# A change to a kernel

A Trainium2 kernel in raw Bass. Each change is traced through the code before it is run; then its result is given, and at the end why.

## The inputs

From the reference program:

~~~python
kernel_name = 'mk_flamingo_gated_d1_seqx_r4_973ce6'
~~~

The reference program's inputs, by name, type and shape:

~~~text
x: float32 [32, 256, 256]
ctx_1024: float32 [32, 256, 256]
g_xattn: float32 [1]
g_ffn: float32 [1]
L0_xattn_Wq: float32 [256, 256]
L0_xattn_bq: float32 [256]
L0_xattn_Wk: float32 [256, 256]
L0_xattn_bk: float32 [256]
L0_xattn_Wv: float32 [256, 256]
L0_xattn_bv: float32 [256]
L0_xattn_Wo: float32 [256, 256]
L0_xattn_bo: float32 [256]
L0_ffn_kernel: bfloat16 [256, 256]
L0_ffn_input_scale: float32 [1]
L0_ffn_kernel_scale: float32 [1]
L0_ffn_bias: bfloat16 [256]
~~~

## The kernel

This version passes the check below. Parts that the changes do not touch are left out, as marked.

~~~python
from contextlib import ExitStack
import concourse.bass as bass
from concourse import mybir
ALU = mybir.AluOpType
ACT = mybir.ActivationFunctionType
AX = mybir.AxisListType
BF16 = mybir.dt.bfloat16
F32 = mybir.dt.float32
I32 = mybir.dt.int32
P = 128
NB = 32
TOK = 256
E = 256
D = 16
NJ = E // D
EC = E // P
TT = TOK // P
TOPK = 64
GH = 8
GT = 2 * GH
RING = 4
OPS = 3
MASKS = 4
PARTS = 3
SPLITS = 96
EPS = 1e-5
BIG = 3.0e38
DROP = 2.0 ** 100
# ... lines 29 to 42 stand in the diff
def head_of(g, n):
    return 4 * (n % 4) + 2 * g + n // 4
# ... lines 45 to 50 left out
def build(nc, x, ctx_in, g_x, g_f, Wq, bq, Wk, bk, Wv, bv, Wo, bo, fk, s_in, s_k, fb, out):
    with ExitStack() as stack:
        def sb(name, shape, dt=F32):
            return stack.enter_context(nc.sbuf_tensor(name, shape, dt))
        def ps(name, shape, dt=F32):
            return stack.enter_context(nc.psum_tensor(name, shape, dt))
        def sem(name):
# ... lines 58 to 64 stand in the diff
        split = [sb(f"split{k}", [P, 3, EC, TOK], BF16) for k in range(2)]
        rest = sb("rest", [P, EC, TOK])
        rows = sb("rows", [SPLITS, NJ, TOK], BF16)
        qs = [sb(f"qs{u}", [SPLITS + PARTS, NJ, NJ, D], BF16) for u in range(OPS)]
        ks = [sb(f"ks{u}", [SPLITS + PARTS, NJ, NJ, D], BF16) for u in range(OPS)]
        v_aug = [sb(f"v_aug{p}", [P, 2 * NJ, 2 * D]) for p in range(2)]
        score_sb = sb("score_sb", [P, RING, GT, TOK])
        mx = sb("mx", [P, RING, GT])
# ... lines 73 to 78 left out
        X = [sb(f"X{k}", [P, 2, GT]) for k in range(2)]
        A = [sb(f"A{k}", [P, 2, GT]) for k in range(2)]
        B = [sb(f"B{k}", [P, 2, GT]) for k in range(2)]
        AB = sb("AB", [P, 2, GT])
        count = [sb(f"count{k}", [P, GT]) for k in range(2)]
        aim = sb("aim", [P, GT])
        newton = sb("newton", [P, GT])
# ... lines 86 to 88 left out
        above = sb("above", [P, 2, GT], I32)
        below = sb("below", [P, 2, GT], I32)
# ... lines 91 to 99 stand in the diff
        following = sb("following", [P, GT, 1 + WINDOW])
        ranks = sb("ranks", [P, WINDOW])
        place = sb("place", [P, GT, WINDOW])
        pick = sb("pick", [P, GT, WINDOW])
        pick65 = sb("pick65", [P, GT, WINDOW])
        s64 = sb("s64", [P, GT])
        s65 = sb("s65", [P, GT])
        unsure_b = sb("unsure_b", [P, GT])
        unsure_f = sb("unsure_f", [1, GT + 1])
        unsure_i = sb("unsure_i", [1, 1], I32)
        numbers = sb("numbers", [1, GT])
# ... lines 111 to 116 stand in the diff
        unfit = sb("unfit", [P, MASKS, 2, TOK], BF16)
        pT_sb = sb("pT_sb", [P, 2, 2 * TOK])
        o_sb = sb("o_sb", [P, NJ, 4 * D])
        attT = sb("attT", [P, EC, TOK])
# ... lines 121 to 147 left out
        ident = sb("ident", [P, P])
# ... lines 149 to 156 left out
        nanrow = sb("nanrow", [P, TT])
        ps_s = ps("ps_s", [P, 2, 512])
        ps_e = ps("ps_e", [P, 2, 512])
        ps_o = ps("ps_o", [P, 512])
# ... lines 161 to 166 stand in the diff
        s_small = sem("small_loaded")
        s_wps = sem("weight_in_psum")
        s_wev = sem("weight_evacuated")
        s_id = sem("constants_ready")
# ... lines 171 to 178 left out
        s_xn = [sem(f"normalised{k}") for k in range(2)]
        s_sp = sem("split_steps")
        s_ft = sem("front_transposed")
        s_fe = sem("front_evacuated")
        s_fp = sem("projection_in_psum")
        s_pe = sem("projection_evacuated")
# ... lines 185 to 187 left out
        s_od = sem("mixed_in_dram")
        s_t0 = sem("thresholds_started")
# ... lines 190 to 196 stand in the diff
        s_load = sem("unsure_counts_ready")
        s_qm = sem("queries_moved")
# ... lines 199 to 239 left out
        def carry(eng):
            eng.sem_inc(s_carrier, 1)
# ... lines 242 to 246 left out
        V_MOVES = NJ * 16
        M_MOVES = 4 * PARTS * 16
        q_scr = nc.dram_tensor("q_scr", (3, E, TOK), BF16).ap()
        k_scr = nc.dram_tensor("k_scr", (3, E, TOK), BF16).ap()
# ... lines 251 to 257 stand in the diff
            return ap[bass.ds(b, 1)].rearrange("b p t e -> p (b t) e")
        def schedule(eng, batch):
            for b in range(4):
                batch(b, b % 2, b % OPS, lambda d, b=b: 0 <= b + d < NB)
            with eng.Fori(4, NB - 4, 2 * OPS) as start:
                i = nc.s_assert_within(start, 4, NB - 4 - 2 * OPS,
                                       skip_runtime_bounds_check_because="the loop's last start is one stride below its end")
                for k in range(2 * OPS):
                    batch(i + k, k % 2, (4 + k) % OPS, lambda d: True)
            for b in range(NB - 4, NB):
                batch(b, b % 2, b % OPS, lambda d, b=b: 0 <= b + d < NB)
        block = stack.enter_context(nc.Block())
# ... lines 270 to 276 stand in the diff
                carry(sp)
                sp.dma_start(ctx_sb[:], one(ctx_dram, b)).then_inc(s_ctx, 16)
            def move_operands(b):
                for k, (scr, levels, stored, moved) in enumerate(((q_scr, Q_LEVELS, s_qd, s_qm),
# ... lines 281 to 392 left out
        def _(pool):
            nc.gpsimd.memset(ident[:], 0.0).then_inc(s_id, 1)
            pool.wait_ge(s_id, 1)
            nc.gpsimd.affine_select(out=ident[:], in_=ident[:], compare_op=ALU.not_equal, fill=1.0, base=0,
                                    pattern=[[-1, P]], channel_multiplier=1).then_inc(s_id, 1)
            pool.wait_ge(s_id, 2)
            nc.gpsimd.tensor_copy(identb[:], ident[:]).then_inc(s_id, 1)
            nc.gpsimd.tensor_scalar(dropb[:], ident[:], -DROP, None, ALU.mult).then_inc(s_id, 1)
            for u in range(OPS):
                pool.wait_ge(s_id, 4 + u)
                nc.gpsimd.memset(ks[u][SPLITS:SPLITS + PARTS], -1.0).then_inc(s_id, 1)
            pool.wait_ge(s_id, 4 + OPS)
# ... lines 405 to 415 stand in the diff
                nc.gpsimd.memset(ranks[:, r:r + 1], float(TOPK - r)).then_inc(s_id, 1)
            with nc.allow_non_contiguous_dma(reason="small vectors"):
                for k, v in enumerate((bq, bk, bv)):
                    pool.dma_start(b_col[:, k, :], v.rearrange("(c p) -> p c", p=P)).then_inc(s_small, 16)
                pool.dma_start(bv_row[:], bv.rearrange("(o n) -> o n", o=1)).then_inc(s_small, 16)
                for dst, v in ((bo_row, bo), (fb_row, fb)):
                    pool.dma_start(dst[:], v.rearrange("(o n) -> o n", o=1).to_broadcast([P, E])).then_inc(s_small, 16)
                for k, v in enumerate((g_x, g_f)):
                    pool.dma_start(gates[:, k:k + 1], v.rearrange("(o n) -> o n", o=1).to_broadcast([P, 1])).then_inc(s_small, 16)
                for k, v in enumerate((s_in, s_k)):
                    pool.dma_start(scl[:, k:k + 1], v.rearrange("(o n) -> o n", o=1).to_broadcast([P, 1])).then_inc(s_small, 16)
                pool.dma_start(fk_sb[:], fk.rearrange("(c p) n -> p c n", p=P)).then_inc(s_small, 16)
            pool.wait_ge(s_id, CONSTANTS)
            def layernorm(b, k, src, dst):
# ... lines 430 to 438 left out
                nc.gpsimd.tensor_scalar(nmr[k][:], nmr[k][:], -1.0, None, ALU.mult).then_inc(s_ln[k], 1)
# ... lines 440 to 444 left out
                ins.then_inc(s_xn[k], 1)
            def front_layernorm(b):
                pool.wait_ge(s_ft, at(b))
                layernorm(b, 0, x_in, xn_sb)
            def split_operands(b):
                for k in range(2):
# ... lines 451 to 456 stand in the diff
                    base = 10 * b + 5 * k
                    hi, mid, lo = (split[k][:, lev] for lev in range(3))
                    nc.gpsimd.tensor_copy(hi, proj[k][:]).then_inc(s_sp, 1)
                    pool.wait_ge(s_sp, base + 1)
                    nc.gpsimd.tensor_tensor(rest[:], proj[k][:], hi, ALU.subtract).then_inc(s_sp, 1)
                    pool.wait_ge(s_sp, base + 2)
                    carry(pool)
                    nc.gpsimd.tensor_copy(mid, rest[:]).then_inc(s_sp, 1)
                    pool.wait_ge(s_sp, base + 3)
                    nc.gpsimd.tensor_tensor(rest[:], rest[:], mid, ALU.subtract).then_inc(s_sp, 1)
                    pool.wait_ge(s_sp, base + 4)
# ... lines 468 to 473 stand in the diff
                pool.wait_ge(s_T, at(16 * (b - OPS + 1)))
                carry(pool)
                nc.gpsimd.tensor_copy((qs, ks)[k][u][0:SPLITS].rearrange("d h j t -> d j h t"),
                                      rows[:].rearrange("d j (h t) -> d j h t", t=D)).then_inc((s_qh, s_kh)[k], 1)
            def gather_maxima(b, p):
                pool.wait_ge(s_copied, 16 * b + 16)
                carry(pool)
                nc.gpsimd.tensor_copy(top[:].rearrange("p (a g j) -> p g a j", a=4, j=2),
                                      mx[:, 2 * p:2 * p + 2, :].rearrange("p s (c a j) -> p (s c) a j", c=2, j=2)).then_inc(s_top, 1)
            def split_maxima(b):
# ... lines 484 to 493 left out
                nc.gpsimd.tensor_tensor(top_rest[:], top_rest[:], parts[:, 1, :], ALU.subtract).then_inc(s_pk, 1)
# ... lines 495 to 497 left out
            def normalise_attention(b, p):
# ... lines 499 to 502 left out
                pool.wait_ge(s_rb, 16 * EC * (b + 1))
                pool.wait_ge(s_Om, O_MOVES * (b + 1))
                nc.gpsimd.tensor_tensor(attT[:], attT[:], recT[:], ALU.mult).then_inc(s_norm, 1)
            def second_layernorm(b, p):
# ... lines 507 to 514 stand in the diff
                nc.gpsimd.tensor_tensor(xq_sb[:], ysum_sb, magic_sb[:], ALU.subtract).then_inc(s_q, 1)
# ... lines 516 to 523 left out
            front_layernorm(2)
# ... lines 525 to 531 stand in the diff
                if has(2):
                    split_operands(b + 2)
                    operands_by_head(b + 2, (u + 2) % OPS, 0)
                if has(-2):
                    second_layernorm(b - 2, p)
                if has(2):
                    operands_by_head(b + 2, (u + 2) % OPS, 1)
                if has(3):
# ... lines 540 to 550 stand in the diff
            for k in range(4):
                pe.wait_ge(s_w, 16 * (k + 1))
                pe.wait_ge(s_wev, at(k))
                for ic in range(EC):
                    for oc in range(EC):
                        ins = nc.tensor.transpose(ps_a[:, ic * E + oc * P:ic * E + oc * P + P],
# ... lines 557 to 564 stand in the diff
                for dst, src in ((ps_a, xn_sb), (ps_b, ctx_sb)):
                    for c in range(EC):
                        for t in range(TT):
# ... lines 568 to 576 stand in the diff
                        ins = nc.tensor.matmul(dst[:, oc * TOK:(oc + 1) * TOK], wT[k][:, ic, oc * P:oc * P + P],
                                               src[:, ic, :], start=(ic == 0), stop=(ic == EC - 1))
                ins.then_inc(s_fp, 1)
            def project_values(b):
                pe.wait_ge(s_pe, 2 * b + 1)
                for t in range(TT):
                    for ic in range(EC):
                        nc.tensor.matmul(ps_a[:, t * E:(t + 1) * E], cT[:, ic, t * P:(t + 1) * P], wT[2][:, ic, :],
# ... lines 585 to 590 stand in the diff
                if g == 0 and n == 0:
# ... lines 592 to 654 left out
            def sum_unsure(i, updated, fed):
                pe.wait_ge(s_x1, at(updated))
                pe.wait_ge(s_f, at(fed))
# ... lines 658 to 671 stand in the diff
                if h:
# ... lines 673 to 676 left out
            def batch(b, p, u, has):
                for g in range(2):
# ... lines 679 to 682 left out
                    for n in range(GH):
                        if has(1) and (g, n) != (1, GH - 1):
                            scores(b + 1, (u + 1) % OPS, *divmod(GH * g + n + 1, GH))
                        if has(2) and (g, n) == (1, GH - 1):
                            scores(b + 2, (u + 2) % OPS, 0, 0)
                        if mixes:
                            mix_stage(mb, mp, mu, mg, n, has(-1))
# ... lines 690 to 706 stand in the diff
            for n in range(GH):
# ... lines 708 to 725 left out
        def _(act):
            for k in range(4):
                act.wait_ge(s_wps, k + 1)
                nc.scalar.copy(wT[k][:].rearrange("p c e -> p (c e)"), ps_a[:]).then_inc(s_wev, 1)
            act.wait_ge(s_small, 16 * 11)
            nc.scalar.activation(tg[:], gates[:], ACT.Tanh).then_inc(s_tanh, 1)
            def evacuate_front(b):
                act.wait_ge(s_ft, b + 1)
                act.wait_ge(s_fp, at(2 * b))
                act.wait_ge(s_fv, at(b))
                nc.scalar.copy(xT[:].rearrange("p c t -> p (c t)"), ps_a[:]).then_inc(s_fe, 1)
                nc.scalar.copy(cT[:].rearrange("p c t -> p (c t)"), ps_b[:]).then_inc(s_fe, 1)
# ... lines 738 to 743 stand in the diff
                                               bias=b_col[:, k, c:c + 1], scale=(D ** -0.5 if k == 0 else 1.0))
                ins.then_inc(s_pe, 1)
            def evacuate_values(b):
                act.wait_ge(s_fv, b + 1)
                act.wait_ge(s_vd, at(16 * b))
                nc.scalar.copy(proj[2][:].rearrange("p t e -> p (t e)"), ps_a[:]).then_inc(s_pv, 1)
# ... lines 750 to 759 stand in the diff
                act.wait_ge(s_T, at(H - MASKS + 1))
                for jh in range(2):
                    t = 2 * n + jh
                    ins = nc.scalar.activation(unfit[:, n % MASKS, jh, :], score_sb[:, slot, t, :], ACT.Relu, scale=-1.0,
                                               bias=thr[:, slot, t:t + 1])
# ... lines 765 to 800 left out
            def batch(b, p, u, has):
                for g in range(2):
                    mb, mp, mu, mg = (b - 1, 1 - p, (u - 1) % OPS, 1) if g == 0 else (b, p, u, 0)
                    mixes = g == 1 or has(-1)
                    guided = g == 0 or has(1)
# ... lines 806 to 812 stand in the diff
                            if has(1) and (g, n) == (0, 2):
# ... lines 814 to 820 left out
                            if has(-3) and (g, n) == (0, 5):
# ... lines 822 to 827 stand in the diff
            LAST = (NB - 1) % OPS
            for n in range(GH):
# ... lines 830 to 843 left out
        def _(dve):
            def moments(b, k, src):
                dve.wait_ge(s_xn[k], at(b))
                for t in range(TT):
                    nc.vector.bn_stats(stat6[k][:, t, :], src[:, t, :]).then_inc(s_bn[k], 1)
                dve.wait_ge(s_bn[k], at(TT * b + TT))
# ... lines 850 to 853 left out
            def front_moments(b):
# ... lines 855 to 860 stand in the diff
            dve.wait_ge(s_tanh, 1)
            nc.vector.tensor_scalar(bo_row[:], bo_row[:], tg[:, 0:1], None, ALU.mult).then_inc(s_init, 1)
# ... lines 863 to 882 left out
            nc.vector.tensor_tensor(kq_sb[:], y_sb[:], magic_sb[:], ALU.add).then_inc(s_kq, 1)
            dve.wait_ge(s_kq, 1)
            def copy_scores(i, slot, n, jh):
                H = GH * i + n
                if jh == 0:
                    dve.wait_ge(s_S, H + 1)
                    dve.wait_ge(s_P, at(H - RING * GH + 1))
                t = 2 * n + jh
# ... lines 891 to 928 stand in the diff
                nc.vector.copy_predicated(lo_side[:], above[:], x[:])
                nc.vector.copy_predicated(hi_side[:], below[:], x[:])
                nc.vector.tensor_tensor(newton[:], newton[:], x[:, 0, :], ALU.add)
                if r:
                    nc.vector.tensor_scalar(far_f[:], square[:], (WINDOW - 1) ** 2 + 0.5, None, ALU.is_gt)
                nc.vector.tensor_scalar(far[:], square[:], (WINDOW - 1) ** 2 + 0.5, None, ALU.is_gt).then_inc(s_upd, 1)
# ... lines 935 to 937 left out
                if r == 0:
                    ins.then_inc(s_thr, 1)
# ... lines 940 to 950 left out
                nc.vector.tensor_tensor(chord[:], chord[:], product[:], ALU.mult).then_inc(s_upd, 1)
                yield
                dve.wait_ge(s_upd, 6)
                nc.vector.tensor_tensor(chord[:], lo_side[:, 0, :], chord[:], ALU.subtract).then_inc(s_upd, 1)
# ... lines 955 to 957 left out
                if r < GUIDES - 1:
                    ins.then_inc(s_thr, 1)
                    dve.sem_clear(s_upd)
                else:
                    ins.then_inc(s_upd, 1)
# ... lines 963 to 1008 stand in the diff
                by_token = "p (j t) -> p t j"
                nc.vector.tensor_scalar(thr[:, slot, bass.ds(t, 1)], thr[:, slot, bass.ds(t, 1)], 0.0, -0.5,
                                        ALU.mult, ALU.add)
                nc.vector.tensor_copy(rest_of.rearrange("p (t j) -> p t j", t=D), s.rearrange(by_token, t=D)).then_inc(s_step, 1)
# ... lines 1013 to 1018 left out
                nc.vector.tensor_scalar(s.rearrange(by_token, t=D), rest_of.rearrange("p (t j) -> p t j", t=D),
                                        -BIG / 2, -1.0, ALU.is_gt, ALU.mult).then_inc(s_step, 1)
                dve.wait_ge(s_step, 2 * ROUNDS + 2)
                dve.sem_clear(s_step)
            def read_unsure(i):
                dve.wait_ge(s_fsum, i + 1)
                carry(dve)
                nc.vector.tensor_scalar(unsure_f[:, 0:GT], ps_x[0:1, 0:GT], 0.0, None, ALU.add, ALU.add,
                                        accum_out=unsure_f[:, GT:GT + 1]).then_inc(s_load, 1)
# ... lines 1028 to 1031 left out
            def settle(i, slot):
# ... lines 1033 to 1035 left out
                with dve.If(total > 0):
# ... lines 1037 to 1041 left out
                    step(nc.vector.tensor_scalar(marked[:, 0:GT], unsure_f[:, 0:GT], 0.0, None, ALU.is_gt, ALU.add,
                                                 accum_out=marked[:, GT:GT + 1]))
# ... lines 1044 to 1050 left out
                    tiles = dve.value_load(listed_i[0:1, GT:GT + 1], min_val=1, max_val=GT)
# ... lines 1052 to 1072 left out
            def prepare_rounding(b, masked_free):
                dve.wait_ge(s_xn[1], b + 1)
                dve.wait_ge(s_q, at(b))
                nc.vector.tensor_scalar(y_sb[:], xb_sb[:], rscl[:, 0:1], None, ALU.mult).then_inc(s_y, 1)
                dve.wait_ge(s_y, b + 1)
                exponent(magic_sb[:], y_sb[:]).then_inc(s_yb, 1)
                dve.wait_ge(s_yb, b + 1)
                magic(magic_sb[:]).then_inc(s_mg, 1)
                dve.wait_ge(s_fin, masked_free)
                magnitude(yabs_sb, y_sb[:]).then_inc(s_nan, 1)
                dve.wait_ge(s_nan, 5 * b + 1)
                nc.vector.tensor_reduce(rowmax[:], yabs_sb, AX.X, ALU.max).then_inc(s_nan, 1)
                dve.wait_ge(s_nan, 5 * b + 2)
                nc.vector.tensor_scalar(nanrow[:], rowmax[:], 464.0, 3.0e38, ALU.is_gt, ALU.mult).then_inc(s_nan, 1)
                dve.wait_ge(s_nan, 5 * b + 3)
                nc.vector.tensor_scalar(nanrow[:], nanrow[:], 3.0e38, None, ALU.mult).then_inc(s_nan, 1)
                dve.wait_ge(s_nan, 5 * b + 4)
                nc.vector.tensor_tensor(rowmax[:], nanrow[:], nanrow[:], ALU.subtract).then_inc(s_nan, 1)
            def finish(b, p, masked_free):
                dve.wait_ge(s_f, b + 1)
                dve.wait_ge(s_fin, masked_free)
                dve.wait_ge(s_nan, 5 * b + 5)
                for t in range(TT):
                    ins = nc.vector.scalar_tensor_tensor(fbias_sb[:, t, :], f_sb[:, t, :], rowmax[:, t:t + 1], fb_row[:],
                                                         ALU.add, ALU.add)
                ins.then_inc(s_fb, 1)
                dve.wait_ge(s_fb, b + 1)
                nc.vector.scalar_tensor_tensor(x_res[p][:], fbias_sb, tg[:, 1:2], x_res[p][:],
                                               ALU.mult, ALU.add).then_inc(s_res, 1)
# ... lines 1102 to 1121 stand in the diff
                    slot = 2 * p + g
                    ahead = (slot + 1) % RING
                    fresh = (slot + 2) % RING
# ... lines 1125 to 1151 stand in the diff
                        next(steps, None)
                        for jh in range(2):
                            next(ending, None)
# ... lines 1155 to 1162 stand in the diff
                        for _ in steps:
                            pass
# ... lines 1165 to 1176 stand in the diff
            schedule(dve, batch)
            read_unsure(2 * NB - 1)
            convert_unsure(2 * NB - 1)
            settle(2 * NB - 1, RING - 1)
            dve.wait_ge(s_fin, FINAL * 2 * NB)
# ... lines 1182 to 1209 left out
~~~

## The check

Each version is built for the chip and then run in the instruction-level simulator with its race detector on. The run must end, and the outputs must be finite and agree with the reference within bounds. A version can fail by a data race, a semaphore race, a deadlock, NaN or inf, wrong values, a read of memory that it has not written, or a refusal by the build. The simulator fills memory that was never written with NaN and refuses most reads of bytes that still belong to an earlier tile.

## Change 1, to the kernel above

~~~diff
--- before.py
+++ after.py
@@ -29,14 +29,19 @@
 Q_LEVELS = (0, 0, 1, 1, 0, 2)
 K_LEVELS = (0, 1, 0, 1, 2, 0)
 ROUNDS = TOPK // 8
-GUIDES = 4
-ACT_TILES = 15
+GUIDES = 3
 AIM = 60.5
 WINDOW = 8
-START = 0.25
-SLOPE = 0.0040 / 2
+START = 0.6745
+SLOPE = 0.0115 / 2
+ROOT_BITS = 532487669.0
 NO_POINT = 1000.0
-QUARTER = GT // GUIDES
+WIDE = ((0, 1, 2, 3), (6, 7, 8, 9), (12, 13, 14, 15))
+NARROW = ((4, 5), (10, 11), ())
+HEADS = ((0, 1, 2), (3, 4, 5), (6, 7))
+QUARTER = 4
+FINAL_BEFORE = (0, 14, 27)
+FINAL = 45
 MASK_LAG, MIX_LAG = 2, 4
 def at(count):
     return max(count, 0) if isinstance(count, int) else count
@@ -58,7 +63,7 @@
             return stack.enter_context(nc.semaphore(name))
         x_in = sb("x_in", [P, TT, E])
         ctx_sb = sb("ctx_sb", [P, TT, E])
-        xn_sb = sb("xn_sb", [P, TT, E])
+        xn_sb = x_in
         xT = sb("xT", [P, EC, TOK])
         cT = sb("cT", [P, EC, TOK])
         proj = [sb(f"proj{k}", [P, EC, TOK]) for k in range(3)]
@@ -91,9 +96,7 @@
         far = sb("far", [P, GT], I32)
         far_f = sb("far_f", [P, GT])
         both = sb("both", [P, GT], I32)
-        minus_twos = sb("minus_twos", [P, 1])
-        act_junk = sb("act_junk", [P, ACT_TILES, TOK], mybir.dt.int8)
-        dve_junk = sb("dve_junk", [P, GT - ACT_TILES, TOK], BF16)
+        act_junk = sb("act_junk", [P, GT, TOK], mybir.dt.int8)
         masked = sb("masked", [P, QUARTER, TOK])
         work = masked[:, 0:2, :]
         final_count = sb("final_count", [P, GT])
@@ -111,6 +114,15 @@
         marked = sb("marked", [1, GT + 1])
         listed = sb("listed", [1, GT])
         listed_i = sb("listed_i", [1, GT + 1], I32)
+        gauss_sq = place[:].bitcast(BF16)
+        gauss_mean = sb("gauss_mean", [P, GT])
+        variance = sb("variance", [P, GT])
+        spread = [sb(f"spread{k}", [P, GT]) for k in range(2)]
+        pick_dims = sb("pick_dims", [P, D])
+        key_sums = sb("key_sums", [P, 2, EC, NJ])
+        key_stats = sb("key_stats", [D, 2 * NJ])
+        key_var = sb("key_var", [D, NJ])
+        gauss_w = sb("gauss_w", [D, NJ, D + 1], BF16)
         ones_c = sb("ones_c", [P, 1])
         ones_r = sb("ones_r", [1, P])
         bv_row = sb("bv_row", [1, E])
@@ -161,6 +173,7 @@
         ps_a = ps("ps_a", [P, 512])
         ps_b = ps("ps_b", [P, 512])
         ps_x = ps("ps_x", [P, 512])
+        ps_mom = ps_b[0:D, 0:2 * NJ]
         ps_xb = ps_x[:, 0:TOK].bitcast(BF16)
         s_carrier = sem("register_waits_carried")
         s_w = sem("weights_loaded")
@@ -190,7 +203,17 @@
         s_upd = sem("update_steps")
         s_thr = sem("thresholds_moved")
         s_cnt = sem("counted_by_scalar")
-        s_dcnt = sem("counted_by_vector")
+        s_fc = sem("final_counts_ready")
+        s_sq = sem("keys_squared")
+        s_ks = sem("key_sums_taken")
+        s_pd = sem("dimension_selector_steps")
+        s_mom = sem("key_moments_in_psum")
+        s_mo = sem("key_moments_evacuated")
+        s_wd = sem("key_spread_steps")
+        s_W = sem("gauss_weights_ready")
+        s_gs = sem("gauss_in_psum")
+        s_ge = sem("gauss_evacuated")
+        s_st = sem("start_steps")
         s_fin = sem("final_steps")
         s_flag = sem("unsure_rows_known")
         s_fsum = sem("unsure_rows_summed")
@@ -251,7 +274,7 @@
         v_scr = nc.dram_tensor("v_scr", (TOK, E), F32).ap()
         o_scr = nc.dram_tensor("o_scr", (2 * D, NJ, TOK), F32).ap()
         r_scr = nc.dram_tensor("r_scr", (NJ, TOK), F32).ap()
-        CONSTANTS = 36 + OPS
+        CONSTANTS = 34 + OPS
         def one_run(ap):
             return ap.rearrange("j (a k) -> (j a) k", k=NJ * TOK // P)
         def one(ap, b):
@@ -270,7 +293,7 @@
         @block.sync
         def _(sp):
             def load_front(b):
-                sp.wait_ge(s_xn[0], at(b))
+                sp.wait_ge(s_ft, at(b))
                 carry(sp)
                 sp.dma_start(x_in[:], one(x_dram, b)).then_inc(s_x, 16)
                 sp.wait_ge(s_ft, at(b))
@@ -405,11 +428,9 @@
             for p in range(2):
                 nc.gpsimd.memset(v_aug[p][:, :, D:2 * D], 1.0).then_inc(s_id, 1)
             nc.gpsimd.memset(half_c[:], -0.5).then_inc(s_id, 1)
-            nc.gpsimd.memset(minus_twos[:], -2.0).then_inc(s_id, 1)
             nc.gpsimd.memset(ones_c[:], 1.0).then_inc(s_id, 1)
             nc.gpsimd.memset(ones_r[:], 1.0).then_inc(s_id, 1)
-            nc.gpsimd.memset(aim[:, 0:ACT_TILES], TOK - 2 * AIM).then_inc(s_id, 1)
-            nc.gpsimd.memset(aim[:, ACT_TILES:GT], -2 * AIM).then_inc(s_id, 1)
+            nc.gpsimd.memset(aim[:], TOK - 2 * AIM).then_inc(s_id, 1)
             for t in range(GT):
                 nc.gpsimd.memset(numbers[:, t:t + 1], float(t + 1)).then_inc(s_id, 1)
             for r in range(WINDOW):
@@ -451,6 +472,8 @@
                     if k == 0:
                         pool.wait_ge(s_q, at(b - 4))
                         carry(pool)
+                        pool.wait_ge(s_ks, at(b))
+                        carry(pool)
                     pool.wait_ge((s_qm, s_km)[k], at(QK_MOVES * b))
                     pool.wait_ge(s_pe, at(2 * b + 1 + k))
                     carry(pool)
@@ -468,6 +491,8 @@
                     carry(pool)
                     nc.gpsimd.tensor_copy(lo, rest[:]).then_inc(s_sp, 1)
                     pool.wait_ge(s_sp, base + 5)
+                    carry(pool)
+                nc.gpsimd.tensor_tensor(rest[:], proj[1][:], proj[1][:], ALU.mult).then_inc(s_sq, 1)
             def operands_by_head(b, u, k):
                 pool.wait_ge((s_qm, s_km)[k], QK_MOVES * (b + 1))
                 carry(pool)
@@ -507,8 +532,10 @@
                 pool.wait_ge(s_y, at(b))
                 carry(pool)
                 layernorm(b, 1, x_res[p], xb_sb)
-            def round_tokens(b):
+            def round_tokens(b, squared):
                 pool.wait_ge(s_mg, b + 1)
+                pool.wait_ge(s_ks, squared)
+                carry(pool)
                 nc.gpsimd.tensor_tensor(ysum_sb, y_sb[:], magic_sb[:], ALU.add).then_inc(s_add, 1)
                 pool.wait_ge(s_add, b + 1)
                 pool.wait_ge(s_qt, at(b))
@@ -525,7 +552,7 @@
             def batch(b, p, u, has):
                 gather_maxima(b, p)
                 if has(-3):
-                    round_tokens(b - 3)
+                    round_tokens(b - 3, b + 2 if has(1) else NB)
                 split_maxima(b)
                 if has(-2):
                     normalise_attention(b - 2, p)
@@ -540,11 +567,11 @@
                     front_layernorm(b + 3)
             pool.wait_ge(s_init, 3)
             schedule(pool, batch)
-            round_tokens(NB - 3)
+            round_tokens(NB - 3, NB)
             for b in (NB - 2, NB - 1):
                 normalise_attention(b, b % 2)
                 second_layernorm(b, b % 2)
-                round_tokens(b)
+                round_tokens(b, NB)
         @block.tensor
         def _(pe):
             pe.wait_ge(s_id, CONSTANTS)
@@ -557,8 +584,9 @@
                                                   w_raw[:, oc, ic * P:ic * P + P], ident[:])
                 ins.then_inc(s_wps, 1)
             pe.wait_ge(s_wev, 4)
-            def front_transposes(b):
+            def front_transposes(b, taken):
                 pe.wait_ge(s_xn[0], b + 1)
+                pe.wait_ge(s_mo, taken)
                 pe.wait_ge(s_ctx, 16 * b + 16)
                 pe.wait_ge(s_pv, at(b))
                 pe.wait_ge(s_pe, at(2 * b))
@@ -568,9 +596,11 @@
                             ins = nc.tensor.transpose(dst[:, c * TOK + t * P:c * TOK + t * P + P],
                                                       src[:, t, c * P:c * P + P], ident[:])
                 ins.then_inc(s_ft, 1)
-            def project(b, k):
+            def project(b, k, estimated):
                 if k == 0:
                     pe.wait_ge(s_fe, 2 * b + 2)
+                else:
+                    pe.wait_ge(s_ge, estimated)
                 dst, src = ((ps_a, xT), (ps_b, cT))[k]
                 for oc in range(EC):
                     for ic in range(EC):
@@ -585,6 +615,25 @@
                                          start=(ic == 0), stop=False)
                     ins = nc.tensor.matmul(ps_a[:, t * E:(t + 1) * E], ones_r[:], bv_row[:], start=False, stop=True)
                 ins.then_inc(s_fv, 1)
+            def key_moments(b):
+                pe.wait_ge(s_ks, b + 1)
+                pe.wait_ge(s_ge, at(2 * b - 2))
+                for c in range(EC):
+                    ins = nc.tensor.matmul(ps_mom, pick_dims[:], key_sums[:, :, c, :], start=(c == 0), stop=(c == EC - 1))
+                ins.then_inc(s_mom, 1)
+            def gauss(b, u, g, evacuated, projected):
+                pe.wait_ge(s_W, b + 1)
+                pe.wait_ge(s_fe, evacuated)
+                pe.wait_ge(s_pe, projected)
+                pe.wait_ge(s_ge, 2 * b + g)
+                for n in range(GH):
+                    h = head_of(g, n)
+                    for jh in range(2):
+                        t = 2 * n + jh
+                        ins = nc.tensor.matmul(ps_b[:, (D + 1) * t:(D + 1) * (t + 1)],
+                                               qs[u][0:D, h, 8 * jh:8 * jh + 8, :].rearrange("d j t -> d (j t)"),
+                                               gauss_w[:, h, :], start=True, stop=True)
+                ins.then_inc(s_gs, 1)
             def scores(b, u, g, n):
                 H = 16 * b + GH * g + n
                 h = head_of(g, n)
@@ -658,14 +707,20 @@
                 pe.wait_ge(s_flag, i + 1)
                 nc.tensor.matmul(ps_x[0:1, 0:GT], ones_c[:], unsure_b[:], start=True, stop=True).then_inc(s_fsum, 1)
             for b in range(2):
-                front_transposes(b)
-                project(b, 0)
-                project(b, 1)
+                front_transposes(b, 0)
+                project(b, 0, 0)
+                project(b, 1, 0)
                 if b == 0:
                     project_values(0)
+            pe.wait_ge(s_pd, 2)
+            pe.wait_ge(s_pe, 4)
+            key_moments(0)
             for g in range(2):
                 for n in range(GH):
                     scores(0, 0, g, n)
+                pe.wait_ge(s_mo, 1)
+                gauss(0, 0, g, 4, 4)
+            key_moments(1)
             scores(1, 1, 0, 0)
             def mix_stage(b, p, u, g, n, before):
                 h = earlier(b, p, u, g, n, MASK_LAG, before)
@@ -690,17 +745,22 @@
                         if has(1) and (g, n) == (0, 0):
                             project_values(b + 1)
                         if has(2) and (g, n) == (0, 2):
-                            front_transposes(b + 2)
+                            front_transposes(b + 2, b + 2)
                         if has(2) and (g, n) == (0, 4):
-                            project(b + 2, 0)
+                            project(b + 2, 0, 0)
                         if has(2) and (g, n) == (0, 6):
-                            project(b + 2, 1)
+                            project(b + 2, 1, 2 * b + 3)
                         if has(-3) and (g, n) == (0, 3):
                             ffn_transposes(b - 3, 2 * b)
                         if has(-3) and (g, n) == (0, 5):
                             ffn_matmul(b - 3)
                         if has(-2) and (g, n) == (1, 2):
                             out_project(b - 2, 2 * b + 1)
+                        if has(1) and n == 5:
+                            gauss(b + 1, (u + 1) % OPS, g, 2 * b + 6 if has(2) else 2 * NB,
+                                  2 * b + 4 + 2 * g if has(2) else 2 * NB)
+                        if has(2) and (g, n) == (1, 7):
+                            key_moments(b + 2)
             schedule(pe, batch)
             sum_unsure(2 * NB - 1, NB - 2, NB - 3)
             LAST = (NB - 1) % OPS
@@ -738,6 +798,8 @@
             def evacuate_projection(b, k):
                 act.wait_ge(s_fp, 2 * b + k + 1)
                 act.wait_ge(s_sp, at(10 * (b - 1) + 5 + 5 * k))
+                if k == 1:
+                    act.wait_ge(s_ks, at(b))
                 src = (ps_a, ps_b)[k]
                 for c in range(EC):
                     ins = nc.scalar.activation(proj[k][:, c, :], src[:, c * TOK:(c + 1) * TOK], ACT.Identity,
@@ -750,10 +812,28 @@
             def guide_counts(i, slot, r):
                 act.wait_ge(s_cnt, at(GUIDES * i + r))
                 act.wait_ge(s_thr, GUIDES * i + r + 1)
-                for t in range(ACT_TILES):
+                for t in range(GT):
                     ins = nc.scalar.activation(act_junk[:, t, :], score_sb[:, slot, t, :], ACT.Sign, scale=-1.0,
                                                bias=X[slot % 2][:, 0, t:t + 1], accum_out=count[slot % 2][:, t:t + 1])
                 ins.then_inc(s_cnt, 1)
+            def evacuate_moments(b):
+                act.wait_ge(s_mom, b + 1)
+                act.wait_ge(s_W, at(b))
+                nc.scalar.copy(key_stats[:], ps_mom).then_inc(s_mo, 1)
+            def evacuate_gauss(i):
+                act.wait_ge(s_gs, i + 1)
+                act.wait_ge(s_st, at(3 * i))
+                act.wait_ge(s_fin, at(FINAL * (i - 2)))
+                both = ps_b[:, 0:(D + 1) * GT].rearrange("p (t d) -> p t d", d=D + 1)
+                nc.scalar.activation(gauss_sq, both[:, :, 0:D], ACT.Square)
+                nc.scalar.copy(gauss_mean[:], both[:, :, D]).then_inc(s_ge, 1)
+            def final_counts(i, slot, r, counted):
+                act.wait_ge(s_fin, FINAL * i + 1)
+                act.wait_ge(s_cnt, counted)
+                for t in NARROW[r]:
+                    ins = nc.scalar.activation(act_junk[:, t, :], score_sb[:, slot, t, :], ACT.Sign, scale=-1.0,
+                                               bias=X[slot % 2][:, 0, t:t + 1], accum_out=final_count[:, t:t + 1])
+                ins.then_inc(s_fc, 1)
             def masks_of(i, slot, n):
                 H = GH * i + n
                 act.wait_ge(s_sel, i + 1)
@@ -806,7 +886,13 @@
                     for r in range(GUIDES):
                         if guided:
                             guide_counts(2 * b + g + 1, (2 * p + g + 1) % RING, r)
-                        for n in (2 * r, 2 * r + 1):
+                        if NARROW[r]:
+                            final_counts(2 * b + g, 2 * p + g, r, GUIDES * (2 * b + g + 1) + (r + 1 if guided else 0))
+                        if has(1) and (g, r) == (0, 0):
+                            evacuate_moments(b + 1)
+                        if has(1) and r == GUIDES - 1:
+                            evacuate_gauss(2 * (b + 1) + g)
+                        for n in HEADS[r]:
                             if mixes:
                                 masks_of(2 * mb + mg, 2 * mp + mg, n)
                                 mixing(mb, mp, mu, mg, n, has(-1))
@@ -822,6 +908,9 @@
                                 evacuate_quantised(b - 3)
                             if has(-3) and (g, n) == (0, 7):
                                 evacuate_ffn(b - 3)
+            evacuate_moments(0)
+            for g in range(2):
+                evacuate_gauss(g)
             for r in range(GUIDES):
                 guide_counts(0, 0, r)
             schedule(act, batch)
@@ -855,6 +944,10 @@
                 dve.wait_ge(s_x, 16 * (b + 1))
                 moments(b, 0, x_in)
             front_moments(0)
+            dve.wait_ge(s_id, CONSTANTS)
+            nc.vector.tensor_reduce(pick_dims[:], ident[:].rearrange("p (k d) -> p d k", d=D), AX.X, ALU.add).then_inc(s_pd, 1)
+            dve.wait_ge(s_pd, 1)
+            nc.vector.tensor_scalar(pick_dims[:], pick_dims[:], 1.0 / TOK, None, ALU.mult).then_inc(s_pd, 1)
             dve.wait_ge(s_small, 16 * 11)
             nc.vector.tensor_scalar(b_col[:, 0, :], b_col[:, 0, :], D ** -0.5, None, ALU.mult).then_inc(s_init, 1)
             nc.vector.tensor_tensor(oscl[:], scl[:, 0:1], scl[:, 1:2], ALU.mult).then_inc(s_init, 1)
@@ -891,38 +984,71 @@
                 ins = nc.vector.tensor_scalar(score_sb[:, slot, t, :], ps_s[:, n % 2, jh * TOK:(jh + 1) * TOK], 0.0, None, ALU.add, ALU.max, accum_out=mx[:, slot, t:t + 1])
                 if jh == 1:
                     ins.then_inc(s_copied, 1)
+            def sum_keys(b):
+                dve.wait_ge(s_sq, b + 1)
+                carry(dve)
+                nc.vector.tensor_reduce(key_sums[:, 0], proj[1][:].rearrange("p c (h t) -> p c h t", t=D), AX.X, ALU.add)
+                nc.vector.tensor_reduce(key_sums[:, 1], rest[:].rearrange("p c (h t) -> p c h t", t=D), AX.X,
+                                        ALU.add).then_inc(s_ks, 1)
+            def root(dst, src):
+                return nc.vector.tensor_scalar(dst.bitcast(I32), src.bitcast(I32), 0.5, ROOT_BITS, ALU.mult, ALU.add)
+            def weigh_keys(b):
+                dve.wait_ge(s_mo, b + 1)
+                carry(dve)
+                dve.wait_ge(s_gs, at(2 * b))
+                carry(dve)
+                nc.vector.tensor_tensor(key_var[:], key_stats[:, 0:NJ], key_stats[:, 0:NJ], ALU.mult).then_inc(s_wd, 1)
+                nc.vector.tensor_copy(gauss_w[:, :, D], key_stats[:, 0:NJ])
+                dve.wait_ge(s_wd, 4 * b + 1)
+                carry(dve)
+                nc.vector.tensor_tensor(key_var[:], key_stats[:, NJ:2 * NJ], key_var[:], ALU.subtract).then_inc(s_wd, 1)
+                dve.wait_ge(s_wd, 4 * b + 2)
+                carry(dve)
+                nc.vector.tensor_scalar(key_var[:], key_var[:], 0.0, None, ALU.max).then_inc(s_wd, 1)
+                dve.wait_ge(s_wd, 4 * b + 3)
+                carry(dve)
+                root(key_var[:], key_var[:]).then_inc(s_wd, 1)
+                dve.wait_ge(s_wd, 4 * b + 4)
+                carry(dve)
+                spreads = key_var[:].rearrange("d (h o) -> d h o", o=1).to_broadcast([D, NJ, D])
+                unit_d = ident[0:D, 0:D].rearrange("d (o e) -> d o e", o=1).to_broadcast([D, NJ, D])
+                nc.vector.tensor_tensor(gauss_w[:, :, 0:D], spreads, unit_d, ALU.mult).then_inc(s_W, 1)
             def start_thresholds(i, slot):
                 x = X[slot % 2]
+                sd = spread[slot % 2]
                 dve.wait_ge(s_copied, GH * i + GH)
                 carry(dve)
+                dve.wait_ge(s_ge, i + 1)
+                carry(dve)
                 dve.wait_ge(s_thr, at(GUIDES * i))
                 carry(dve)
-                nc.vector.tensor_scalar(x[:, 0, :], mx[:, slot, :], START, None, ALU.mult).then_inc(s_thr, 1)
+                dve.wait_ge(s_fc, at(2 * (i - 1)))
+                carry(dve)
+                nc.vector.tensor_reduce(variance[:], gauss_sq, AX.X, ALU.add).then_inc(s_st, 1)
                 nc.vector.memset(A[slot % 2][:], NO_POINT)
-                nc.vector.memset(B[slot % 2][:], -NO_POINT).then_inc(s_t0, 1)
-                dve.wait_ge(s_t0, i + 1)
-                carry(dve)
-            def guide_counts(i, slot, r):
-                dve.wait_ge(s_thr, GUIDES * i + r + 1)
-                for t in range(ACT_TILES, GT):
-                    ins = nc.vector.scalar_tensor_tensor(dve_junk[:, t - ACT_TILES, :], score_sb[:, slot, t, :],
-                                                         X[slot % 2][:, 0, t:t + 1], minus_twos[:].to_broadcast([P, TOK]), ALU.is_gt, ALU.mult, accum_out=count[slot % 2][:, t:t + 1])
-                ins.then_inc(s_dcnt, 1)
+                nc.vector.memset(B[slot % 2][:], -NO_POINT)
+                dve.wait_ge(s_st, 3 * i + 1)
+                carry(dve)
+                root(sd[:], variance[:]).then_inc(s_st, 1)
+                dve.wait_ge(s_st, 3 * i + 2)
+                carry(dve)
+                nc.vector.scalar_tensor_tensor(x[:, 0, :], sd[:], START, gauss_mean[:], ALU.mult, ALU.add).then_inc(s_st, 1)
+                dve.wait_ge(s_st, 3 * i + 3)
+                carry(dve)
+                dve.sem_inc(s_thr, 1)
             def update_thresholds(i, slot, r):
                 x = X[slot % 2]
                 lo_side, hi_side = A[slot % 2], B[slot % 2]
                 off = x[:, 1:2, :].to_broadcast([P, 2, GT])
                 dve.wait_ge(s_cnt, GUIDES * i + r + 1)
                 carry(dve)
-                dve.wait_ge(s_dcnt, GUIDES * i + r + 1)
-                carry(dve)
                 nc.vector.tensor_tensor(x[:, 1, :], aim[:], count[slot % 2][:], ALU.subtract).then_inc(s_upd, 1)
                 yield
                 dve.wait_ge(s_upd, 1)
                 nc.vector.tensor_scalar(above[:], off, 0.0, None, ALU.is_gt)
                 nc.vector.tensor_scalar(below[:], off, 0.0, None, ALU.is_le)
                 nc.vector.tensor_tensor(square[:], x[:, 1, :], x[:, 1, :], ALU.mult)
-                nc.vector.scalar_tensor_tensor(newton[:], x[:, 1, :], SLOPE, mx[:, slot, :], ALU.mult,
+                nc.vector.scalar_tensor_tensor(newton[:], x[:, 1, :], SLOPE, spread[slot % 2][:], ALU.mult,
                                                ALU.mult).then_inc(s_upd, 1)
                 yield
                 dve.wait_ge(s_upd, 2)
@@ -963,46 +1089,76 @@
                     yield
                     dve.wait_ge(s_upd, 8)
                     dve.sem_clear(s_upd)
-            FINAL = 2 * GT + GUIDES + 7
-            def final_tiles(i, slot, q):
-                tiles = range(q * QUARTER, (q + 1) * QUARTER)
-                base = FINAL * i + (2 * QUARTER + 1) * q + (q > 0)
+            def final_tiles(i, slot, r):
+                wide, narrow = WIDE[r], NARROW[r]
+                base = FINAL * i + FINAL_BEFORE[r]
                 dve.wait_ge(s_fin, at(base))
                 carry(dve)
-                if q == 0:
+                if r == 0:
                     nc.vector.tensor_copy(following[:, :, 0], X[slot % 2][:, 0, :]).then_inc(s_fin, 1)
                     base += 1
-                for k, t in enumerate(tiles):
+                for k, t in enumerate(wide):
                     nc.vector.tensor_scalar(masked[:, k, :], score_sb[:, slot, t, :], X[slot % 2][:, 0, t:t + 1], None,
                                             ALU.is_gt, ALU.add, accum_out=final_count[:, t:t + 1]).then_inc(s_fin, 1)
                 yield
                 dve.wait_ge(s_fin, base + QUARTER)
-                scores = score_sb[:, slot, q * QUARTER:(q + 1) * QUARTER, :]
+                scores = score_sb[:, slot, wide[0]:wide[0] + QUARTER, :]
                 nc.vector.scalar_tensor_tensor(masked[:], masked[:], -BIG, scores,
                                                ALU.mult, ALU.add).then_inc(s_fin, 1)
                 yield
                 dve.wait_ge(s_fin, base + QUARTER + 1)
                 carry(dve)
-                for k, t in enumerate(tiles):
+                for k, t in enumerate(wide):
                     nc.vector.max(following[:, t, 1:], masked[:, k, :]).then_inc(s_fin, 1)
+                yield
+                base += 2 * QUARTER + 1
+                if narrow:
+                    dve.wait_ge(s_fin, base)
+                    carry(dve)
+                    for k, t in enumerate(narrow):
+                        nc.vector.scalar_tensor_tensor(masked[:, k, :], score_sb[:, slot, t, :], X[slot % 2][:, 0, t:t + 1],
+                                                       score_sb[:, slot, t, :], ALU.is_le, ALU.mult).then_inc(s_fin, 1)
+                yield
+                if narrow:
+                    dve.wait_ge(s_fin, base + len(narrow))
+                    carry(dve)
+                    for k, t in enumerate(narrow):
+                        nc.vector.max(following[:, t, 1:], masked[:, k, :]).then_inc(s_fin, 1)
             def final_thresholds(i, slot):
-                base = FINAL * i + 2 * GT + GUIDES + 1
+                base = FINAL * i + 36
+                by_scalar = final_count[:, 4:].rearrange("p (a t) -> p a t", t=6)[:, :, 0:2]
+                dve.wait_ge(s_fc, 2 * i + 2)
+                carry(dve)
                 dve.wait_ge(s_fin, base)
-                counts = final_count[:].rearrange("p (t o) -> p t o", o=1).to_broadcast([P, GT, WINDOW])
+                carry(dve)
+                nc.vector.tensor_scalar(by_scalar, by_scalar, -0.5, TOK / 2, ALU.mult, ALU.add).then_inc(s_fin, 1)
+                nc.vector.tensor_tensor(s65[:], following[:, :, 1], following[:, :, 0], ALU.is_ge).then_inc(s_fin, 1)
+                yield
+                dve.wait_ge(s_fin, base + 2)
+                carry(dve)
+                nc.vector.scalar_tensor_tensor(s64[:], s65[:], 4.0 * TOK, final_count[:],
+                                               ALU.mult, ALU.add).then_inc(s_fin, 1)
+                counts = s64[:].rearrange("p (t o) -> p t o", o=1).to_broadcast([P, GT, WINDOW])
                 places = ranks[:].rearrange("p (o r) -> p o r", o=1).to_broadcast([P, GT, WINDOW])
+                yield
+                dve.wait_ge(s_fin, base + 3)
+                carry(dve)
                 nc.vector.tensor_tensor(place[:], counts, places, ALU.is_equal).then_inc(s_fin, 1)
                 yield
-                dve.wait_ge(s_fin, base + 1)
+                dve.wait_ge(s_fin, base + 4)
+                carry(dve)
                 nc.vector.tensor_tensor(pick[:], place[:], following[:, :, 0:WINDOW], ALU.mult).then_inc(s_fin, 1)
                 nc.vector.tensor_tensor(pick65[:], place[:], following[:, :, 1:1 + WINDOW], ALU.mult).then_inc(s_fin, 1)
                 yield
-                dve.wait_ge(s_fin, base + 3)
+                dve.wait_ge(s_fin, base + 6)
+                carry(dve)
                 nc.vector.tensor_reduce(s64[:], pick[:], AX.X, ALU.add).then_inc(s_fin, 1)
                 nc.vector.tensor_reduce(s65[:], pick65[:], AX.X, ALU.add).then_inc(s_fin, 1)
                 yield
-                dve.wait_ge(s_fin, base + 5)
+                dve.wait_ge(s_fin, base + 8)
+                carry(dve)
                 nc.vector.tensor_copy(thr[:, slot, :], s64[:]).then_inc(s_fin, 1)
-                nc.vector.tensor_tensor(unsure_b[:], s64[:], s65[:], ALU.is_le).then_inc(s_flag, 1)
+                nc.vector.scalar_tensor_tensor(unsure_b[:], s65[:], 0.0, s64[:], ALU.max, ALU.is_ge).then_inc(s_flag, 1)
             def select_tile(slot, t):
                 s = score_sb[:, slot, bass.ds(t, 1), :].rearrange("p o k -> p (o k)")
                 rest_of = work[:, 0, :]
@@ -1102,20 +1258,19 @@
                 dve.wait_ge(s_res, b + 1)
                 carry(dve)
             front_moments(1)
+            sum_keys(0)
+            weigh_keys(0)
             for i in range(2):
                 for n in range(GH):
                     copy_scores(i, i, n, 0)
                     copy_scores(i, i, n, 1)
-                if i == 0:
-                    start_thresholds(0, 0)
+                start_thresholds(i, i)
             for r in range(GUIDES):
-                guide_counts(0, 0, r)
-                if r == GUIDES - 1:
-                    start_thresholds(1, 1)
                 for _ in update_thresholds(0, 0, r):
                     pass
                 if r == 1:
                     front_moments(2)
+                    sum_keys(1)
             def batch(b, p, u, has):
                 for g in range(2):
                     i = 2 * b + g
@@ -1125,27 +1280,32 @@
                     mixed = (slot - 1) % RING
                     mixes = g == 1 or has(-1)
                     guided = g == 0 or has(1)
+                    def copy(n, jh):
+                        if has(1):
+                            copy_scores(i + 2, fresh, n, jh)
                     for r in range(GUIDES):
+                        last = r == GUIDES - 1
                         finals = final_tiles(i, slot, r)
                         next(finals)
-                        if guided:
-                            guide_counts(i + 1, ahead, r)
                         if r == 0 and mixes:
                             read_unsure(i - 1)
-                        if has(1):
-                            copy_scores(i + 2, fresh, 2 * r, 0)
+                        copy(HEADS[r][0], 0)
                         next(finals)
                         if r == 0 and mixes:
                             convert_unsure(i - 1)
-                        if has(1):
-                            copy_scores(i + 2, fresh, 2 * r, 1)
-                        next(finals, None)
+                        copy(HEADS[r][0], 1)
+                        next(finals)
                         if r == 0 and mixes:
                             settle(i - 1, mixed)
-                        last = r == GUIDES - 1
+                        if has(1) and (g, r) == (0, 0):
+                            weigh_keys(b + 1)
+                        if has(2) and (g, r) == (1, 2):
+                            sum_keys(b + 2)
+                        next(finals)
+                        copy(HEADS[r][1], 0)
+                        copy(HEADS[r][1], 1)
+                        next(finals, None)
                         if last and has(1):
-                            for jh in range(2):
-                                copy_scores(i + 2, fresh, 2 * r + 1, jh)
                             start_thresholds(i + 2, fresh)
                         steps = update_thresholds(i + 1, ahead, r) if guided else iter(())
                         ending = final_thresholds(i, slot) if last else iter(())
@@ -1155,8 +1315,8 @@
                             next(steps, None)
                         for jh in range(2):
                             next(ending, None)
-                            if has(1) and not last:
-                                copy_scores(i + 2, fresh, 2 * r + 1, jh)
+                            if not last:
+                                copy(HEADS[r][2], jh)
                             next(steps, None)
                         for _ in ending:
                             next(steps, None)
@@ -1165,12 +1325,12 @@
                         if (g, r) == (0, 0):
                             transpose_maxima(b)
                         if has(-3) and (g, r) == (0, 0):
-                            prepare_rounding(b - 3, FINAL * i + 2 * QUARTER + 2)
+                            prepare_rounding(b - 3, FINAL * i + 14)
                         if has(-2) and (g, r) == (0, 0):
                             invert(b - 2)
                         if has(-3) and (g, r) == (1, 0):
-                            finish(b - 3, 1 - p, FINAL * i + 2 * QUARTER + 2)
-                        if has(-2) and (g, r) == (1, 2):
+                            finish(b - 3, 1 - p, FINAL * i + 14)
+                        if has(-2) and (g, r) == (1, 1):
                             update_residual(b - 2, p)
                         if has(3) and (g, r) == (1, 1):
                             front_moments(b + 3)
~~~

### Trace

1. The diff, hunk by hunk.
   - Constants: GUIDES 4 to 3, START and SLOPE change, WIDE/NARROW/HEADS, FINAL=45, FINAL_BEFORE.
   - `xn_sb = x_in`. `act_junk` takes 16 tiles; `dve_junk` and `minus_twos` go.
   - New gauss buffers, with `gauss_sq` over `place` and `ps_mom` over `ps_b`.
   - New semaphores s_fc, s_sq, s_ks, s_pd, s_mom, s_mo, s_wd, s_W, s_gs, s_ge, s_st; s_dcnt goes. CONSTANTS is 34+OPS.
   - SP: `load_front` waits s_ft. Pool: memsets, key squares in `rest`, waits on s_ks.
   - PE: `key_moments`, `gauss`, and extra waits in `front_transposes` and `project`.
   - ACT: 16-tile guide counts, moments, gauss, final counts.
   - DVE: `sum_keys`, `weigh_keys`, new start, new finals, new prologue, new batch order.

2. CONSTANTS. The `minus_twos` memset goes, and two `aim` memsets become one, so two increments of s_id go: 36 to 34. This closes.

3. Does FINAL agree with the increments of s_fin?
   - r=0: 1 copy, 4 counts, 1 mask, 4 maxima, 2 narrow masks, 2 narrow maxima = 14.
   - r=1: 4+1+4+2+2 = 13, total 27. r=2: 9, total 36.
   - `final_thresholds`: 2+1+1+2+2+1 = 9, total 45.
   - FINAL_BEFORE = (0, 14, 27), base 36, and waits at base+2, +3, +4, +6, +8 all match. `masked_free` = FINAL*i+14 is the end of r=0.

4. Does `xn_sb = x_in` let a load overwrite data in use? `load_front(b)` waits `s_ft` at b, so the transposes of batch b-1, the last readers, are done. The layernorm output lands before `s_xn[0]`, which the transposes wait for. This closes on the printed waits; the layernorm body is left out.

5. Is `gauss_sq` over `place` safe?
   - Shape: [P,16,8] F32 becomes [P,16,16] BF16, matching `both[:, :, 0:D]`.
   - `evacuate_gauss(i+2)` waits s_fin FINAL*i, so the finals of i-1 are over.
   - DVE reads it in `start_thresholds(i+2)` after `s_ge`, and waits `s_st` before the finals of i write `place`.
   - Both directions are ordered.

6. Final counts on ACT. `final_count[:, 4:]` splits into 2 by 6, and its first two columns are tiles 4, 5, 10, 11, equal to NARROW. X of tile set i is rewritten by `start_thresholds(i+2)`, which waits s_fc at 2*(i+1), both final counts of i. The sum of Sign(x - s) is turned into a count by -0.5 and TOK/2. Does a guide count rewrite junk tiles 4 and 5 behind a final count? In batch 0, g=0, DVE waits s_mo from `evacuate_moments(1)`, issued after that final count, before the update that releases the next guide count. Later halves lean on mixing waits, it seems; part of these are left out.

7. PE additions. `gauss` writes `ps_b` columns up to 17*16 = 272, within one bank of 512 fp32. `ps_mom` uses 32 columns on 16 partitions. Each waits for the evacuations of the previous user (s_fe, s_pe, s_ge, and s_mo in `front_transposes`). In the prologue, gauss(0, g=0) waits s_W 1, fe 4, pe 4, ge 0, all reachable: DVE issues `sum_keys(0)` and `weigh_keys(0)` before the score copies, and ACT issues `evacuate_moments(0)` before its guide counts. After s_ge reaches 1, gauss for g=1 proceeds.

8. s_thr, steady state. Per tile set i, `start_thresholds` adds 1 through `dve.sem_inc(s_thr, 1)`, update r=0 adds 1 (`if r == 0: ins.then_inc(s_thr, 1)`), and r=1 adds 1 under `if r < GUIDES - 1`. That is 3 = GUIDES.
   - In a middle half i, `start_thresholds(i+2)` is called at r=2, before the last update of i+1.
   - By then i+2 starts and 2*(i+2) updates have counted, 3*(i+2).
   - The wait `dve.wait_ge(s_thr, at(GUIDES * i))` with argument i+2 asks for 3*(i+2), which is met.

9. s_thr, prologue. The new lines are:
   - `for i in range(2):`, eight heads of `copy_scores`, then `start_thresholds(i, i)`.
   - only afterwards `for r in range(GUIDES):` with `update_thresholds(0, 0, r)`.

   Trip i=0: the wait asks for at(0) = 0 and passes; s_ge 1 comes from ACT; s_thr becomes 1. Trip i=1: the score copies run, and s_ge 2 is reached because PE's gauss(0, g=1) needs s_ge 1 and ACT's second evacuation needs s_st 3, both met. The next wait asks s_thr >= GUIDES*1 = 3, with s_thr at 1.

10. Can anything else raise s_thr from 1 to 3? The two missing increments are those of `update_thresholds(0, 0, 0)` and `(0, 0, 1)`, which stand after this wait on the same DVE queue. ACT's `guide_counts` only waits on s_thr; r=0 runs at 1, raises s_cnt to 1, and r=1 asks for 2 and stops. Might an increment in left-out lines supply it? The old prologue gives a check: start(1) was called at r=3, with 1 start and updates r=0,1,2, total 4, exactly the old GUIDES*1. The later halves also count exactly in step 8, and one extra increment would release guide counts early. So no hidden source is indicated. The wait is unchanged in the diff while its call moved ahead of the updates.

11. Consequence. DVE stops at start(1). ACT stops at guide count r=1. PE stops at `key_moments(1)`, which asks s_ks 2, since `sum_keys(1)` is issued by DVE after update r=1. Pool eventually stops on DVE work as well. The other engines wait, directly or not, on DVE, which waits on its own later instructions for ever.

12. Other places, briefly. `pick_dims` waits for the constants before reading `ident`. `weigh_keys` orders each in-place step by s_wd, four per batch. `sum_keys(0)` waits s_sq 1, which Pool raises after the squares. The new operands are SBUF, or PSUM read by ACT, and the tensor_scalar on an I32 view is an ordinary DVE form; the Trainium skill says its ALU computes in fp32, so the multiply and add give an approximate root, which guides the start and, as `spread`, the `newton` steps. Space: `xn_sb` gives back 2 KiB and `dve_junk` more, against small additions.

13. Weighing. The counts, aliases and bank reuse examined hold where printed. The wait in `start_thresholds(1, 1)` for 3 at value 1 does not depend on timing and comes in the prologue, before the main loop. The forecast is a hang there, met before any output could be compared; a race flagged earlier is possible but not shown.

Verdict before the run: it deadlocks (chance of passing: 3 in 100).

### Result

The version deadlocked.

~~~text
DeadlockException: Deadlock detected!
simulate(): machine quiescent with 18 timeline(s) still parked — deadlock:
  Core 0: DVE waits for an instruction of its own.
  The program has branches, so an instruction said to be still to come may never run.
  Core 0: DVE is stuck at I-13890 (EventSemaphore, just before kernel.py:1027): thresholds_moved (Sem130) is 1 and must be >= 3. DVE I-13904 (EventSemaphore, just before kernel.py:1045) would add 1, but comes 10 instructions after this wait, on the same engine; 82 more instructions would add to it.
  Core 0: PE is stuck at I-4054 (EventSemaphore, just before kernel.py:622): key_sums_taken (Sem134) is 1 
~~~

## Trying a fix

Step 9 found it: thresholds_moved is 1 and must be >= 3 in `start_thresholds(1, 1)`, whose increments follow on DVE. Start 1 must follow two updates. A printed wait also lags its place: `key_moments(b)` needs `2 * b` evacuations before reusing `ps_b`, not `2 * b - 2`.

~~~diff
--- before.py
+++ after.py
@@ -618,5 +618,5 @@
             def key_moments(b):
                 pe.wait_ge(s_ks, b + 1)
-                pe.wait_ge(s_ge, at(2 * b - 2))
+                pe.wait_ge(s_ge, 2 * b)
                 for c in range(EC):
                     ins = nc.tensor.matmul(ps_mom, pick_dims[:], key_sums[:, :, c, :], start=(c == 0), stop=(c == EC - 1))
@@ -1265,6 +1265,9 @@
                     copy_scores(i, i, n, 0)
                     copy_scores(i, i, n, 1)
-                start_thresholds(i, i)
+                if i == 0:
+                    start_thresholds(0, 0)
             for r in range(GUIDES):
+                if r == GUIDES - 1:
+                    start_thresholds(1, 1)
                 for _ in update_thresholds(0, 0, r):
                     pass
~~~

Start 0 and updates 0 and 1 raise `s_thr` to 3; start 1 then raises it to 4, which releases the first guide count of set 1. The stronger `s_ge` wait is reachable: ACT evacuates before heads 6 and 7, and that evacuation does not need `key_moments`. The remaining risk is a race or wrong values in the main loop, which the early hang hid, chiefly `act_junk` reuse. A pass is somewhat more likely than not. Chance of passing: 63 in 100.

The patched version failed with a data race.

~~~text
RaceCondition: Single-core race (core 0)
WRITE(act_junk) without proper synchronization with prior op WRITE(act_junk) which is Activation instruction #108, but this WRITE is only synchronized with Activation instructions through #107.
Prior Instruction I-9235 : ACT Activation wait:S[counted_by_scalar]>=5 out=[dt.int8@act_junk_set+2560:[[4096, 128], [1, 256]], dt.float32@final_count_set+10:[[16, 128], [1, 1]]] in=[dt.float32@score_sb_set+2560:[[16384, 128], [1, 256]], dt.float32@X0_set+10:[[32, 128], [1, 1]], -1, 0] func=ActivationFunctionType.Sign 
Current Instruction I-9254 : ACT Activation out=[dt.int8@act_junk_set+2560:[[4096, 128], [1, 256]], dt.float32@count1_set+10:[[16, 128], [1, 1]]] in=[dt.float32@score_sb_set+6656:[[16384, 128], [1, 256]], dt.float32@X1_set+10:[[32, 128], [1, 1]], -1, 0] func=ActivationFunctionType.Sign 
~~~

### A second try, on top of the first

The first fault is gone: the run passes the prologue, and a second fault that the deadlock hid now shows. The message names tile 10 of `act_junk` (offset 2560, 256 bytes a tile). The prior write, waiting for counted_by_scalar >= 5, is `final_counts(0, 0, 1, 5)` on X0; the current one is `guide_counts(1, 1, 2)` on X1. That guide count waits for `s_cnt` 5, from before the final count, and for an update that need not follow it. ACT is synchronised only through #107, and the prior write is #108. Sharing junk tiles between both loops set this off. Before `guide_counts(i, slot, r)`, exactly `2 * (i - 1) + r` final counts were issued, each raising `s_fc`. Waiting for that number covers tiles 4, 5, 10 and 11 in every half and needs no more space.

~~~diff
--- before.py
+++ after.py
@@ -813,4 +813,5 @@
                 act.wait_ge(s_cnt, at(GUIDES * i + r))
                 act.wait_ge(s_thr, GUIDES * i + r + 1)
+                act.wait_ge(s_fc, at(2 * (i - 1) + r))
                 for t in range(GT):
                     ins = nc.scalar.activation(act_junk[:, t, :], score_sb[:, slot, t, :], ACT.Sign, scale=-1.0,
~~~

The awaited increments come earlier on ACT, so no cycle arises: set 1 asks for 0, 1 and 2, and set 0 for none. In the loop the sum is 2 per earlier set plus `r`, matching two non-empty `NARROW` groups. Final counts already wait for guide counts, so both directions are ordered. A further race deeper in the main loop, or wrong selection values, may still be hidden; the printed waits for the other buffers appear to hold. Chance of passing: 68 in 100.

The patched version passed the check.

The passing run confirms both cures: start 1 now follows two updates, and each guide count follows the earlier final counts on `act_junk`. It was not run on a chip. "exactly `2 * (i - 1) + r`" is false for set 0 at r = 0 and 1, where it is negative and `at` makes it 0. The changed `s_ge` wait in `key_moments` was named by no message and tested alone by no run. No printed line reads `act_junk`, so the race that the last patch removes is not shown to change any output.

## Why change 1 failed

A wait on an in-order engine can count only increments that earlier instructions or other engines supply. `start_thresholds(i, slot)` asks for `GUIDES * i`, and its remaining increments here come from DVE itself. The wait also stands in the original kernel, where start 1 came at r = 3 with a count of 1 + 3 = 4, equal to `GUIDES`.

The second rule: for the check, two writes to the same bytes from one compute engine other than PE still need an explicit drain, or a wait that counts the first or something ordered after it. In the printed lines of the original kernel only the scalar engine's guide counts wrote `act_junk`, and `s_cnt` ordered them. The change added `final_counts`, which raises `s_fc`, yet only DVE waited for it. A guide count waited for the previous guide count and for its update, and at `guide_counts(1, 1, 2)`, where the run stopped, neither had to follow the final count between them.

A chip would hang on the first fault too: the Trainium skill on debugging hangs names unsatisfiable semaphore waits as a cause, and no timing supplies the increments. Not run.

The trace in hindsight. The forecast was right. Steps 8 to 10 decided it, and step 11 predicted PE's stop at `key_moments(1)`. Step 10's "no hidden source is indicated" leaned on left-out lines, and the message settles it. The counts recounted (14, 13, 9 and 9 making 45; 34; 3*(i+2); 272 columns) agree with the code.

Step 6 fell short. It tested guide counts against tiles 4 and 5 only, and the wait on `s_mo` that it cites comes in r = 0 of batch 0. Nothing it names orders tiles 10 and 11, and the first try's run stopped at tile 10 in that same half. Whether "Later halves lean on mixing waits" would have held there was not tested, since the patched version waits on `s_fc` before each guide count.

Step 7 says too much where it has each PE addition wait for the evacuation of the previous user: `key_moments(b)` waited for `s_ge` only at 2*b - 2, while the gauss of batch b-1 with g=1, issued earlier into `ps_b`, is evacuated at 2*b. Any order there had to come from other waits. The patched version asks for 2*b, but no run shows that the old count raced.

To carry over. When a change moves a call that waits on a counting semaphore ahead of other calls on the same in-order engine, count in the prologue how many increments precede it, since a steady-state count that balances does not cover the first trip. When a change gives a buffer a second writer, check every tile of it in both directions, on the same engine too.
